# A change to a kernel

A Trainium2 kernel in raw Bass. Each change is traced through the code before it is run; then its result is given, and at the end why.

## The inputs

From the reference program:

~~~python
kernel_name = 'mk_flamingo_gated_d2_seqx_r4_1784e0'
~~~

The reference program's inputs, by name, type and shape:

~~~text
x: float32 [4, 512, 512]
itok_BxS_13_99985: int32 [4, 512]
ctx_2048: float32 [4, 512, 512]
g_xattn: float32 [2]
g_ffn: float32 [2]
L0_ffn_w_gate: float32 [2048, 512]
L0_ffn_w_up: float32 [2048, 512]
L0_ffn_w_down: float32 [512, 2048]
L1_xattn_gamma: float32 []
L1_ffn_gate_w: float32 [512, 64]
L1_ffn_bias: float32 [64]
L1_ffn_w_gate: float32 [64, 512, 192]
L1_ffn_w_up: float32 [64, 512, 192]
L1_ffn_w_down: float32 [64, 192, 512]
L1_ffn_ws_gate: float32 [512, 192]
L1_ffn_ws_up: float32 [512, 192]
L1_ffn_ws_down: float32 [192, 512]
~~~

## The kernel

This version passes the check below. Parts that the changes do not touch are left out, as marked.

~~~python
from contextlib import ExitStack, contextmanager
import numpy as np
import concourse.bass as bass
from concourse import mybir
F32 = mybir.dt.float32
BF16 = mybir.dt.bfloat16
FP8 = mybir.dt.float8e4
F32R = mybir.dt.float32r
I32 = mybir.dt.int32
I16 = mybir.dt.int16
ALU = mybir.AluOpType
ACT = mybir.ActivationFunctionType
AX = mybir.AxisListType
P = 128
D = 512
B, S = 4, 512
T = B * S
NT = T // P
KD = D // P
# ... lines 20 to 34 left out
HEADS = 8
DH = D // HEADS
# ... lines 37 to 41 left out
FR = F1 - P
ARENA_COLS = 14 * 1024
ROWS = T + CAP
RW = D + E1
def need(eng, sem, value):
    if isinstance(value, int) and value <= 0:
        return
    eng.wait_ge(sem, value)
def stand(eng):
    eng.nop(nofuse=True)
class Steps:
    def __init__(self, eng, sem, done=0):
        self.eng, self.sem, self.fixed = eng, sem, done
        self.turn, self.per = None, 0
    def link(self, ins, plain=False):
        ins.then_inc(self.sem, 1)
        self.fixed += 1
        self.eng.wait_ge(self.sem, self.fixed if self.turn is None else self.turn * self.per + self.fixed)
        if plain:
            stand(self.eng)
        return ins
    @contextmanager
    def loop(self, count, per):
        start = self.fixed
        with self.eng.Fori(0, count) as turn:
            self.turn, self.per = turn, per
            yield turn
            self.turn = None
        assert self.fixed - start == per, (self.fixed - start, per)
        self.fixed = start + count * per
def build(nc, x, ids, ctx, g_xattn, g_ffn, w_gate, w_up, w_down, gamma, gate_w, bias,
          ew_gate, ew_up, ew_down, sw_gate, sw_up, sw_down, out):
    x_v = x.rearrange("b (r p) d -> p (b r) d", p=P)
    ctx_v = ctx.rearrange("b (r p) d -> p (b r) d", p=P)
# ... lines 76 to 79 left out
    with ExitStack() as st:
        def sb(name, shape, dt=F32):
            return st.enter_context(nc.sbuf_tensor(name, shape, dt))
        def sem(name):
            return st.enter_context(nc.semaphore(name))
        chains = {}
        def steps(eng, name):
            if name not in chains:
                chains[name] = Steps(eng, sem(f"{name}_steps"))
            chains[name].eng = eng
            return chains[name]
        X = sb("X", [P, NT, D])
        CT = sb("CT", [P, B, KD, S])
        SLAB = sb("SLAB", [P, 48 * 256])
        XNT = sb("XNT", [P, KD, T])
        ident = sb("ident", [P, P])
# ... lines 96 to 100 left out
        tgate = sb("tgate", [P, 8])
        gam = sb("gam", [P, 1])
        stats = sb("stats", [P, NT, 6])
        mv = sb("mv", [P, NT, 2])
        rstd = sb("rstd", [P, NT])
# ... lines 106 to 108 left out
        place = ExitStack()
        whole = [place.enter_context(nc.sbuf_tensor("ARENA", [P, ARENA_COLS], F32))]
        used = [0]
        def arena(cols, dt=F32):
            a = whole[0][:, used[0]:used[0] + cols]
            used[0] += cols
            assert used[0] <= whole[0].shape[1], used[0]
            return a if dt is F32 else a.bitcast(dt)
# ... lines 117 to 120 left out
        def bank(n, m=1):
            return PS[:, 512 * n:512 * (n + m)]
# ... lines 123 to 150 left out
        with nc.Block() as block:
            @block.sync
            def _(sp):
                sp.dma_start(idi[0:NT, :], ids_v).then_inc(ids_in, 16)
                sp.dma_start(gates[:, 0:2], g_xattn.rearrange("(a n) -> a n", a=1).to_broadcast([P, 2])).then_inc(g_in, 16)
                sp.dma_start(gates[:, 2:4], g_ffn.rearrange("(a n) -> a n", a=1).to_broadcast([P, 2])).then_inc(g_in, 16)
                sp.dma_start(gam[:, :], gamma.rearrange("(a n) -> a n", a=1).to_broadcast([P, 1])).then_inc(g_in, 16)
                for g in range(4):
                    sp.dma_start(X[:, 4 * g:4 * g + 4, :], x_v[:, 4 * g:4 * g + 4, :]).then_inc(x_in[g], 16)
                for r in range(4):
                    sp.dma_start(cbuf[:, r, :], ctx_v[:, r, :]).then_inc(c_in[r], 16)
                with sp.Fori(1, B) as b:
                    for r in range(4):
                        sp.wait_ge(c_turned, b * 4 + (r - 3))
                        sp.dma_start(cbuf[:, r, :], ctx_v[:, bass.ds(b * 4 + r, 1), :]
                                     .rearrange("p a d -> p (a d)")).then_inc(c_in[r], 16)
            @block.gpsimd
            def _(pool):
# ... lines 169 to 183 left out
                def deviations(g):
# ... lines 185 to 187 left out
                    pool.tensor_tensor(rstd[:, four], rstd[:, four], neg_half[:, 0:1].to_broadcast([P, 4]), ALU.pow).then_inc(rstd_ready, 1)
# ... lines 189 to 207 left out
            def _(dve):
# ... lines 209 to 258 left out
                def normal_four(g):
                    dve.wait_ge(rstd_ready, g + 1)
                    for i in range(4 * g, 4 * g + 4):
                        need(dve, scattered[i % 8], 16 * (i // 8))
                        dve.tensor_scalar(hbuf[:, i % 8, :], X[:, i, :], mv[:, i, 0:1], rstd[:, i:i + 1],
                                          ALU.subtract, ALU.mult).then_inc(h_ready, 1)
# ... lines 265 to 284 left out
            def _(pe):
                pe.wait_ge(made, 1)
                pe.wait_ge(idf_ready, 1)
                pe.transpose(bank(0)[:, 0:NT], idf[0:NT, :], ident[0:NT, 0:NT]).then_inc(id_turned, 1)
# ... lines 289 to 305 left out
            def _(act):
                own = steps(act, "act")
                act.wait_ge(g_in, 48)
                own.link(act.activation(tgate[:, 0:4], gates[:, :], ACT.Tanh))
                own.link(act.activation(tgate[:, 4:5], tgate[:, 1:2], ACT.Copy, scale=gam[:, 0:1]))
                own.link(act.activation(tgate[:, 5:6], tgate[:, 2:3], ACT.Copy, scale=float(4 ** A_SHIFT)))
                with act.Fori(0, B) as b:
                    for r in range(4):
                        act.wait_ge(c_turned, b * 4 + (r + 1))
                        act.activation(CT[:, bass.ds(b, 1), :, r * P:(r + 1) * P].rearrange("p a k s -> p (a k) s"),
                                       bank(4 + r % 2).rearrange("p (k s) -> p k s", k=KD), ACT.Copy).then_inc(ct_out, 1)
# ... lines 317 to 353 left out
        def one(v, i):
            if isinstance(i, int):
                return v[:, i, :]
            return v[:, bass.ds(i, 1), :].rearrange("p a d -> p (a d)")
        def live(i, shift, low=0, high=NT):
            return not isinstance(i, int) or low <= i + shift < high
        def walk(eng, step, first, pairs, last):
            for j in range(first):
                step(j, j % 2)
            with eng.Fori(0, pairs) as turn:
                for par in range(2):
                    step(turn * 2 + (first + par), par)
            for j in range(first + 2 * pairs, last):
                step(j, j % 2)
        with nc.Block() as block:
            @block.sync
            def _(sp):
                def load_h(j, r):
                    sp.dma_start(hin[:, r, :], one(slot_in_v, j)).then_inc(h_in[r], 16)
                def load_w(n, par, c=None, r=None):
                    need(sp, wy_ready, n - 1)
                    sp.dma_start(wraw[:, par, 0:D], one(w_gate_v, n)).then_inc(w_in[par], 16)
                    sp.dma_start(wraw[:, par, D:2 * D], one(w_up_v, n)).then_inc(w_in[par], 16)
                    src = w_down_v[:, n // 4, n % 4, :] if c is None else \
                        w_down_v[:, bass.ds(c, 1), r, :].rearrange("p a d -> p (a d)")
                    sp.dma_start(wraw[:, par, 2 * D:3 * D], src).then_inc(w_in[par], 16)
                def store_y(j, par):
                    sp.wait_ge(y_out, j + 1)
                    sp.dma_start(one(slot_out_v, j), ysb[:, par, :]).then_inc(y_stored[par], 16)
# ... lines 383 to 417 left out
            def _(pe):
# ... lines 419 to 458 left out
                def step(j, par, r, count=None):
                    e_now, e_next = expert(j), expert(j + 1)
                    if not isinstance(j, int):
                        pe.wait_ge(h_in[r], count)
                    turn_h(j + 1, r)
                    turn_a(j, par)
                    z(j + 1, 1 - par, e_next)
                    y(j, par, e_now)
                    if not isinstance(j, int) or j < NT:
                        turn_w(j)
# ... lines 469 to 479 left out
            def _(act):
                def ht(j, par):
                    act.wait_ge(h_turned, j + 1)
                    need(act, z_done, j - 1)
                    act.activation(hT[:, par, :], bank(0), ACT.Copy).then_inc(ht_out, 1)
# ... lines 485 to 488 left out
                def at(j, par):
                    act.wait_ge(a_turned, j + 1)
                    need(act, y_done, j - 1)
                    act.activation(aT[:, par, :], bank(1), ACT.Copy).then_inc(at_out, 1)
                def y(j, par):
                    act.wait_ge(y_done, j + 1)
                    act.activation(ysb[:, par, :], bank(4 + par), ACT.Copy).then_inc(y_out, 1)
                def weights(n, c, r):
                    act.wait_ge(wq_turned, n + 1)
                    src = bank(6, 2).bitcast(BF16).rearrange("p (m k s) -> p m k s", m=4, k=KD)
                    cols = bass.ds(n * P, P) if not isinstance(n, int) else slice(n * P, n * P + P)
                    act.activation(WGT[:, :, cols], src[:, 0], ACT.Copy)
                    act.activation(WUT[:, :, cols], src[:, 1], ACT.Copy)
                    part = bass.ds(c * 4, 4) if not isinstance(c, int) else slice(4 * c, 4 * c + 4)
                    act.activation(WDT[:, part, r * P:(r + 1) * P], src[:, 2], ACT.Copy).then_inc(wq_out, 1)
                def step(j, q, turn=None):
                    par = q % 2
                    if live(j, 1, high=SLOTS):
                        ht(j + 1, 1 - par)
                    at(j, par)
                    if turn is not None:
                        weights(j - 1, turn if q else turn - 1, (q + 3) % 4)
                    elif 0 < j <= NT:
                        weights(j - 1, (j - 1) // 4, (j - 1) % 4)
                    if live(j, 1, high=SLOTS):
                        silu(j + 1, 1 - par)
                    if turn is None:
                        need(act, y_stored[par], 16 * (j // 2))
                    else:
                        act.wait_ge(y_stored[par], turn * 32 + 16 * (q // 2))
                    y(j, par)
# ... lines 520 to 529 left out
            def _(dve):
# ... lines 531 to 535 left out
                def scales(n, r, count=None):
# ... lines 537 to 540 left out
                    dve.tensor_scalar(winv[:, r, :].bitcast(I16), wm[:, r, :].bitcast(I16), -1.0, float(254 << 7),
                                      ALU.mult, ALU.add).then_inc(winv_ready, 1)
# ... lines 543 to 557 left out
                def step(j, q, count=None):
                    if live(j, 2):
                        scales(j + 2, (q + 2) % 4, count)
                    if live(j, 1):
                        sizes(j + 1, (q + 1) % 4)
                    if live(j, 0):
                        rounded_back(j, q % 4)
                    if live(j, 1, high=SLOTS):
                        product(j + 1, (q + 1) % 2)
# ... lines 567 to 578 left out
            def _(pool):
                def normal(n, r):
                    par = r % 2
                    pool.wait_ge(winv_ready, n + 1)
                    need(pool, wu_ready, n - 1)
                    stand(pool)
                    pool.tensor_tensor(blocks(wy[:, par, :]), blocks(wraw[:, par, :]), spread(winv[:, r, :]), ALU.mult).then_inc(wy_ready, 1)
                def push(n, par):
# ... lines 587 to 589 left out
                    pool.tensor_tensor(wu[:, par, :], ws[:, par, :], wy[:, par, :], ALU.add).then_inc(wu_ready, 1)
                def step(j, q):
                    if live(j, 2):
                        normal(j + 2, (q + 2) % 4)
                    if live(j, 1):
                        push(j + 1, (q + 1) % 2)
# ... lines 596 to 632 left out
        def part(a, i):
            return a[:, i:i + 1] if isinstance(i, int) else a[:, bass.ds(i, 1)]
        def flat(a, i, c):
            return a[:, i, c:c + 1] if isinstance(i, int) else a[:, bass.ds(i, 1), c:c + 1].rearrange("p a d -> p (a d)")
# ... lines 637 to 641 left out
        with nc.Block() as block:
            @block.gpsimd
            def _(pool):
# ... lines 645 to 670 left out
                def gather_four(g):
                    for i in range(4 * g, 4 * g + 4):
                        if g:
                            pool.wait_ge(yg_in[i % 4], 16 * g)
                        pool.indirect_dma_start(yg[:, i, :], None, slot_out,
                                                bass.IndirectOffsetOnAxis(ap=slot[:, i:i + 1], axis=0)).then_inc(yg_in[i % 4], 16)
# ... lines 677 to 682 left out
                def step(i, par):
                    if live(i, -1):
                        back_i(i - 1, 1, 1 - par)
                    if live(i, 1):
                        back_h(i + 1, 1 - par)
                    if live(i, 2):
                        deviation(i + 2, par)
                    if live(i, 0):
                        normal_i(i, 0, par)
                    if live(i, 2):
                        normal_h(i + 2)
                    if live(i, 0):
                        back_i(i, 0, par)
                        normal_i(i, 1, par)
# ... lines 697 to 706 left out
            def _(dve):
                own = steps(dve, "dve")
                def enter(i, r, count):
# ... lines 710 to 712 left out
                    own.link(dve.scalar_tensor_tensor(out=one(X, i), in0=one(yg, i), scalar=tgate[:, 0:1], in1=one(X, i),
                                                      op0=ALU.mult, op1=ALU.add), plain=True)
                    own.link(dve.bn_stats(st1[:, par, :], one(X, i)), plain=True)
                    dve.bn_aggr(mv1[:, par, :], st1[:, par, :]).then_inc(x1_ready, 1)
                def measure_h(i, par):
# ... lines 718 to 720 left out
                    own.link(dve.tensor_scalar(hn, one(X, i), mv1[:, par, 0:1], rs1[:, par:par + 1], ALU.subtract, ALU.mult))
                    own.link(dve.tensor_reduce(hmax, blocks(hn), AX.X, ALU.max, apply_absolute_value=True))
                    own.link(dve.tensor_scalar(hm[:, par, :].bitcast(I32), hmax.bitcast(I32), EXP_MASK, None, ALU.bitwise_and))
                    dve.tensor_scalar(hinv.bitcast(I32), hm[:, par, :].bitcast(I32), -1.0, MX_INV, ALU.mult, ALU.add).then_inc(hinv_ready, 1)
                def cast_h(i):
                    dve.wait_ge(hy_ready, i + 1)
                    need(dve, qh_ready, i)
                    stand(dve)
# ... lines 729 to 735 left out
                def measure_i(i, h, par):
# ... lines 737 to 739 left out
                    own.link(dve.tensor_reduce(imax, blocks(inter[:, par, h, :]), AX.X, ALU.max, apply_absolute_value=True))
                    own.link(dve.tensor_scalar(im[:, par, h, :].bitcast(I32), imax.bitcast(I32), EXP_MASK, None, ALU.bitwise_and))
                    dve.tensor_scalar(iinv[:, h, :].bitcast(I32), im[:, par, h, :].bitcast(I32), -1.0, MX_INV,
                                      ALU.mult, ALU.add).then_inc(iinv_ready, 1)
                def cast_i(i, h):
                    dve.wait_ge(iy_ready, i * 2 + (h + 1))
                    need(dve, iq_ready, i * 2 + (h - 1))
                    stand(dve)
                    dve.tensor_scalar(ic[:, h, :], iy[:, h, :], A_TOP, -A_TOP, ALU.min, ALU.max, saturate=False).then_inc(ic_ready, 1)
                def leave(i):
                    dve.wait_ge(down_done, i + 1)
                    own.link(dve.scalar_tensor_tensor(out=one(X, i), in0=bank(7), scalar=tgate[:, 5:6], in1=one(X, i),
                                                      op0=ALU.mult, op1=ALU.add), plain=True)
                    dve.bn_stats(one(stats, i), one(X, i)).then_inc(x2_ready, 1)
# ... lines 754 to 757 left out
                def step(i, par, r=None, count=None):
# ... lines 759 to 763 left out
                    if live(i, -2):
                        leave(i - 2)
# ... lines 766 to 780 left out
                with own.loop((NT - 4) // 4, 4 * 10) as turn:
# ... lines 782 to 785 left out
            @block.tensor
            def _(pe):
# ... lines 788 to 816 left out
                def step(i, par):
                    if live(i, 0):
                        gate_up(i, 0, par)
                        gate_up(i, 1, par)
                    if live(i, -1):
                        turn_i(i - 1, 0, 1 - par)
                    if live(i, 0):
                        gate_up(i, 2, par)
                        gate_up(i, 3, par)
                    if live(i, -1):
                        turn_i(i - 1, 1, 1 - par)
                    if live(i, 1):
                        turn_h(i + 1, 1 - par)
                    if live(i, -1):
                        down(i - 1)
                turn_h(0, 0)
                walk(pe, step, 2, (NT - 4) // 2, NT + 1)
            @block.scalar
            def _(act):
                def qt(i, par):
                    act.wait_ge(qh_turned, i + 1)
                    need(act, gu_done, i * 4 - 4)
                    act.activation(QT[:, par, :], bank(4).bitcast(BF16)[:, 0:D], ACT.Copy).then_inc(qt_out, 1)
                def silu(i, c):
                    act.wait_ge(gu_done, i * 4 + (c + 1))
                    need(act, inter_ready, i * 4 + (c - 1))
                    act.activation(gsil[:, c % 2, :], bank(c % 2), ACT.Silu, scale=float(2 ** A_SHIFT)).then_inc(gsil_ready, 1)
                def it(i, h):
                    act.wait_ge(it_turned, i * 2 + (h + 1))
                    need(act, down_done, i)
                    act.activation(IT[:, HI * h:HI * (h + 1)], bank(5 + h).bitcast(BF16), ACT.Copy).then_inc(it_out, 1)
                def step(i, par):
                    if live(i, 0):
                        silu(i, 0)
                        silu(i, 1)
                    if live(i, -1):
                        it(i - 1, 0)
                    if live(i, 0):
                        silu(i, 2)
                        silu(i, 3)
                    if live(i, 1):
                        qt(i + 1, 1 - par)
                    if live(i, -1):
# ... lines 860 to 892 stand in the diff
        ewd = [s[:, 2 * KD * F1:EW].rearrange("p (m d) -> p m d", m=2) for s in slabs]
        ew_gate_v = ew_gate.rearrange("e (p k) f -> p e (k f)", p=P)
        ew_up_v = ew_up.rearrange("e (p k) f -> p e (k f)", p=P)
        ew_down_v = ew_down.rearrange("e f d -> f e d")
        def hidden_product(pe, places, gate_up, part, rhs):
            for k in range(KD):
                for n in ((0,), (0, 1), (1,))[part]:
                    cols, dst = (slice(P, F1), places[part][n * FR:(n + 1) * FR]) if part == 1 else (slice(0, P), places[part])
                    last = pe.matmul(dst, gate_up[:, n, k, cols], rhs(k), start=(k == 0), stop=(k == KD - 1))
            return last
        def load_expert(sp, e, r):
            sp.dma_start(slabs[r][:, 0:KD * F1], one(ew_gate_v, e)).then_inc(ew_in[r], 16)
            sp.dma_start(slabs[r][:, KD * F1:2 * KD * F1], one(ew_up_v, e)).then_inc(ew_in[r], 16)
            sp.dma_start(ewd[r][:, 0, :], one(ew_down_v[0:P], e)).then_inc(ew_in[r], 16)
            sp.dma_start(ewd[r][0:FR, 1, :], one(ew_down_v[P:F1], e)).then_inc(ew_in[r], 16)
# ... lines 908 to 925 stand in the diff
                def deviations(tiles):
                    own.link(pool.tensor_scalar(rstd[:, tiles], mv[:, tiles, 1], EPS, None, ALU.add))
# ... lines 928 to 1135 stand in the diff
        sw_in, bias_in, zero2_set, spare_stored = sem("sw_in"), sem("bias_in"), sem("zero2_set"), sem("spare_stored")
        lg_done, lg_out, lg_turned, score_ready = sem("lg_done"), sem("lg_out"), sem("lg_turned"), sem("score_ready")
        rw_ready, rw_stored, key_ready, key_turned, key_out = (
            sem(n) for n in ("rw_ready", "rw_stored", "key_ready", "key_turned", "key_out"))
        list_ready, list_turned, idx_ready, iota2_set = sem("list_ready"), sem("list_turned"), sem("idx_ready"), sem("iota2_set")
        sgu_done, ssil_ready, ub_ready, hs_ready, sd_done, sh_ready, acc_ready = (
            sem(n) for n in ("sgu_done", "ssil_ready", "ub_ready", "hs_ready", "sd_done", "sh_ready", "acc_ready"))
        acc_stored = [sem(f"acc_stored{r}") for r in range(2)]
        place.close()
        place = st.enter_context(ExitStack())
        whole[0] = place.enter_context(nc.sbuf_tensor("ARENA5", [P, ARENA_COLS], F32))
        BIG = 1e30
        used[0] = 0
        NE = NT * E1
        wsgu = arena(2 * KD * F1).rearrange("p (n k f) -> p n k f", n=2, k=KD)
# ... lines 1151 to 1171 left out
        ct_flat = CT[:, :, :, :].rearrange("p b k s -> p (b k s)")
# ... lines 1173 to 1184 left out
        with nc.Block() as block:
            @block.sync
            def _(sp):
                sp.dma_start(gw, gate_w.rearrange("(p k) e -> p k e", k=KD)).then_inc(bias_in, 16)
                sp.dma_start(biasb, bias.rearrange("(a n) -> a n", a=1).to_broadcast([P, E1])).then_inc(bias_in, 16)
# ... lines 1190 to 1202 left out
                with sp.Fori(0, NT // 2) as turn:
                    for r in range(2):
                        sp.wait_ge(acc_ready, turn * 2 + (r + 1))
                        sp.dma_start(one(out_v, turn * 2 + r), accb[:, r, :]).then_inc(acc_stored[r], 16)
# ... lines 1207 to 1212 left out
            @block.gpsimd
            def _(pool):
                own = steps(pool, "pool")
# ... lines 1216 to 1220 left out
                for g in range(4):
                    four = slice(4 * g, 4 * g + 4)
                    pool.wait_ge(stats3_ready, g + 1)
                    own.link(pool.tensor_scalar(rstd[:, four], mv[:, four, 1], EPS, None, ALU.add))
                    pool.tensor_tensor(rstd[:, four], rstd[:, four], neg_half[:, 0:1].to_broadcast([P, 4]), ALU.pow).then_inc(rstd3_ready, 1)
                pool.wait_ge(spare_stored, 32)
                def chunk(g):
                    for m in range(2):
# ... lines 1229 to 1231 left out
                        rows_m = slice(0, (P, FR)[m])
                        pool.tensor_tensor(hs[rows_m, m, :], ssil[rows_m, m, :], ub[rows_m, m, :], ALU.mult).then_inc(hs_ready, 1)
                    for n in range(4):
# ... lines 1235 to 1237 left out
                        pool.tensor_tensor(accb[:, n % 2, :], one(X, i), sh[:, n % 2, :], ALU.add).then_inc(acc_ready, 1)
                chunk(0)
                with pool.Fori(1, GCH) as g:
                    chunk(g)
            @block.vector
            def _(dve):
                own = steps(dve, "dve")
                for i in range(NT):
                    last = dve.bn_aggr(mv[:, i, :], stats[:, i, :])
                    if i % 4 == 3:
                        last.then_inc(stats3_ready, 1)
                for i in range(NT):
# ... lines 1250 to 1254 left out
                    dve.tensor_scalar(xnb[:, i % 8, :], X[:, i, :], mv[:, i, 0:1], rstd[:, i:i + 1],
                                      ALU.subtract, ALU.mult).then_inc(xn_ready, 1)
                dve.wait_ge(bias_in, 32)
                def route(h):
                    first, count = NT // 2 * h, NT // 2
                    tiles = slice(first, first + count)
                    dve.wait_ge(score_ready, h + 1)
                    own.link(dve.tensor_tensor(sc_b[:, tiles], scores_sb[:, tiles], biasb.unsqueeze(1).to_broadcast([P, count, E1]), ALU.add))
# ... lines 1263 to 1265 left out
                    own.link(dve.tensor_reduce(g1, by_group, AX.X, ALU.max))
                    own.link(dve.tensor_tensor(tmp_group, by_group, spread(g1, PERG), ALU.is_equal))
                    own.link(dve.tensor_reduce(g2, tmp_group, AX.X, ALU.add))
                    own.link(dve.scalar_tensor_tensor(out=tmp_group, in0=tmp_group, scalar=-BIG, in1=by_group,
                                                      op0=ALU.mult, op1=ALU.add))
                    own.link(dve.tensor_reduce(g3, tmp_group, AX.X, ALU.max))
                    own.link(dve.tensor_scalar(g2, g2, 1.5, None, ALU.is_ge))
                    own.link(dve.tensor_tensor(g4, g1, g2, ALU.mult))
                    own.link(dve.tensor_scalar(g2, g2, -1.0, BIG, ALU.add, ALU.mult))
                    own.link(dve.tensor_tensor(g4, g4, g2, ALU.add))
                    own.link(dve.tensor_tensor(g3, g3, g4, ALU.max))
                    own.link(dve.memset(gext[:, tiles], BIG))
                    own.link(dve.tensor_tensor(gext[:, tiles, 0:GROUPS], gsm[:, 0, tiles], gsm[:, 2, tiles], ALU.add))
# ... lines 1279 to 1325 left out
            def _(pe):
# ... lines 1327 to 1397 left out
                pe.transpose(bank(3)[0:CAP, 0:E1], lists, ident[0:E1, 0:E1]).then_inc(list_turned, 1)
            @block.scalar
            def _(act):
                def columns_out(g):
                    for i in range(4 * g, 4 * g + 4):
                        act.wait_ge(xn_turned, i + 1)
                        act.activation(XNT[:, :, i * P:(i + 1) * P], bank(i % 2).rearrange("p (k s) -> p k s", k=KD), ACT.Copy).then_inc(xnt_out, 1)
                def logits_out(t):
                    act.wait_ge(lg_done, t + 1)
                    act.activation(lgb[:, t, :], bank(2), ACT.Copy).then_inc(lg_out, 1)
# ... lines 1408 to 1420 left out
                def shared_hidden(g, halves=(0, 1)):
                    for m in halves:
                        act.wait_ge(sgu_done, 2 * g + m + 1)
                        need(act, hs_ready, 2 * g)
                        if m == 0:
                            act.activation(ssil[:, 0, :], bank(0), ACT.Silu).then_inc(ssil_ready, 1)
                            act.activation(ub[:, 0, :], bank(1), ACT.Copy).then_inc(ub_ready, 1)
                        else:
                            act.activation(ssil[0:FR, 1, :], bank(6)[0:FR, :], ACT.Silu).then_inc(ssil_ready, 1)
                            act.activation(ub[0:FR, 1, :], bank(6)[FR:2 * FR, :], ACT.Copy).then_inc(ub_ready, 1)
                def shared_out(g):
                    for n in range(4):
# ... lines 1433 to 1435 left out
                        act.activation(sh[:, n % 2, :], bank(4 + i % 2), ACT.Copy, scale=tgate[:, 3:4]).then_inc(sh_ready, 1)
                def keys_out(h):
                    act.wait_ge(key_turned, h + 1)
                    act.activation(keys[:, h * T // 2:(h + 1) * T // 2], bank(2, 2)[0:E1, :], ACT.Copy).then_inc(key_out, 1)
# ... lines 1440 to 1464 left out
        with nc.Block() as block:
            @block.sync
            def _(sp):
                with sp.Fori(1, E1 // 4) as turn:
                    for r in range(4):
                        sp.wait_ge(y6_done, turn * 4 + (r - 3))
                        load_expert(sp, turn * 4 + r, r)
            @block.gpsimd
            def _(pool):
                def gather(e, r):
# ... lines 1475 to 1477 left out
                    pool.tensor_copy(cur[0:CAP, r:r + 1], part(idx[0:CAP, :], e)).then_inc(cur_ready, 1)
                    pool.wait_ge(cur_ready, gather_count(e))
                    stand(pool)
                    pool.indirect_dma_start(xg[0:CAP, r, :], None, rows,
                                            bass.IndirectOffsetOnAxis(ap=cur[0:CAP, r:r + 1], axis=0)).then_inc(g_in6[r], 16)
                def gather_count(e):
                    return e + 1 if isinstance(e, int) and e < 4 else e * 2 - 3
                def add(e, r):
                    need(pool, added, e * 16)
                    stand(pool)
                    pool.tensor_copy(cur[0:CAP, 4 + r:5 + r], part(idx[0:CAP, :], e)).then_inc(cur_ready, 1)
# ... lines 1489 to 1491 left out
                    pool.indirect_dma_start(out, bass.IndirectOffsetOnAxis(ap=cur[0:CAP, 4 + r:5 + r], axis=0),
                                            ob[0:CAP, r, :], None, compute_op=ALU.add).then_inc(added, 16)
# ... lines 1494 to 1508 left out
            def _(pe):
# ... lines 1510 to 1551 left out
            def _(act):
                def bt(e, par):
                    act.wait_ge(row_turned, e + 1)
                    need(act, gu6_done, e - 1)
                    act.activation(bT[:, par].rearrange("p k c -> p (k c)"), bank(par)[:, 0:KD * CAP], ACT.Copy).then_inc(bt_out, 1)
                def silu6(e, par):
# ... lines 1558 to 1560 left out
                    act.activation(uc[0:FR, par, :], bank(2 + par)[FR:2 * FR, CAP:2 * CAP], ACT.Copy).then_inc(sil6_ready, 1)
                def step(e, par):
                    bt(e + 2, par)
                    silu6(e + 1, 1 - par)
# ... lines 1565 to 1570 left out
            def _(dve):
# ... lines 1572 to 1620 left out
~~~

## The check

Each version is built for the chip and then run in the instruction-level simulator with its race detector on. The run must end, and the outputs must be finite and agree with the reference within bounds. A version can fail by a data race, a semaphore race, a deadlock, NaN or inf, wrong values, a read of memory that it has not written, or a refusal by the build. The simulator fills memory that was never written with NaN and refuses most reads of bytes that still belong to an earlier tile. The race detector takes semaphore waits and drains, with what follows from them, as order. Queue order serves between TensorE's matmuls and transposes, except in the row-tile case below; on another engine it does not order a compute instruction's write after an earlier compute instruction's read, whatever the distance. It also counts as data races, when nothing orders them, two engines on one PSUM bank and 32-partition quadrant, reads included; two matmuls from different row tiles of one tiling mode into one bank and quadrant; and two Pool instructions in which different Q7 cores both read or both write the same 16 partitions, the cores being counted from each operand's start partition. A wait on an engine's compute instruction covers its earlier compute instructions. Most reads of SBUF or PSUM bytes last written under another tensor's name are refused, padding included.

## Change 1, to the kernel above

~~~diff
--- before.py
+++ after.py
@@ -860,33 +860,30 @@
                         it(i - 1, 1)
                 qt(0, 0)
                 walk(act, step, 2, (NT - 4) // 2, NT + 1)
-        k_in = [sem(f"k_in{r}") for r in range(2)]
-        k_high_ready, k_low_ready, q_high_ready, q_low_ready = (
-            sem(n) for n in ("k_high_ready", "k_low_ready", "q_high_ready", "q_low_ready"))
-        stats2_ready, rstd2_ready, s_done, max_ready, e_ready, rec_ready, p_ready = (
-            sem(n) for n in ("stats2_ready", "rstd2_ready", "s_done", "max_ready", "e_ready", "rec_ready", "p_ready"))
-        p_turned, pt_out, vt_ready, pv_done, x3_ready = (
-            sem(n) for n in ("p_turned", "pt_out", "vt_ready", "pv_done", "x3_ready"))
+        k_in = [sem(f"k_in{r}") for r in range(4)]
+        stats2_ready, rstd2_ready, q_ready, s_done, max_ready, e_ready, rec_ready = (
+            sem(n) for n in ("stats2_ready", "rstd2_ready", "q_ready", "s_done", "max_ready", "e_ready", "rec_ready"))
+        p_turned, pt0_out, pt1_out, rec_spread, rec_out = (
+            sem(n) for n in ("p_turned", "pt0_out", "pt1_out", "rec_spread", "rec_out"))
+        pv_done, pv_scaled, x_added, x3_ready = (sem(n) for n in ("pv_done", "pv_scaled", "x_added", "x3_ready"))
         ew_in = [sem(f"ew_in{r}") for r in range(4)]
-        pp_ready = sem("pp_ready")
         place.close()
         place = ExitStack()
-        rounded = place.enter_context(nc.sbuf_tensor("ROUNDED", [P, 12 * D], F32R))
-        whole[0] = place.enter_context(nc.sbuf_tensor("ARENA4", [P, ARENA_COLS - 12 * D], F32))
+        whole[0] = place.enter_context(nc.sbuf_tensor("ARENA4", [P, ARENA_COLS], F32))
         used[0] = 0
-        k_high, k_low = (rounded[:, n * 4 * D:(n + 1) * 4 * D].rearrange("p (r h d) -> p r h d", r=2, h=2) for n in range(2))
-        q = rounded[:, 8 * D:12 * D].rearrange("p (h r d) -> p h r d", h=2, r=2)
-        k_raw = arena(4 * D).rearrange("p (r h d) -> p r h d", r=2, h=2)
-        qn = arena(D)
-        prob = arena(8 * D).rearrange("p (v c d) -> p v c d", v=4, c=2)
+        keys4 = arena(4 * D).rearrange("p (r d) -> p r d", r=4)
+        qn = arena(2 * D).rearrange("p (r d) -> p r d", r=2)
+        prob = arena(8 * D).rearrange("p (r h d) -> p r h d", r=4, h=2)
         PT = [[xnt_flat[:, (2 * h + r) * 4 * D:(2 * h + r + 1) * 4 * D].rearrange("p (k d) -> p k d", k=KD) for r in range(2)]
               for h in range(2)]
-        VT = arena(2 * D).rearrange("p (r k s) -> p r k s", r=2, k=KD)
-        nmax = arena(8).rearrange("p (v c) -> p v c", c=2)
-        esum = arena(8).rearrange("p (v c) -> p v c", c=2)
-        rec = arena(8).rearrange("p (v c) -> p v c", c=2)
-        ctx_h = ctx.rearrange("b (r h p) d -> p (b r) h d", h=2, p=DH)
+        nmax = arena(8).rearrange("p (r h) -> p r h", h=2)
+        esum = arena(16).rearrange("p (r h c) -> p r h c", r=2, h=2)
+        rec = arena(16).rearrange("p (r h c) -> p r h c", r=2, h=2)
+        rec_sb = arena(2 * D).rearrange("p (r d) -> p r d", r=2)
+        pv_sb = arena(2 * D).rearrange("p (r d) -> p r d", r=2)
         SCALE = 1.0 / DH ** 0.5
+        CH = D // P
+        STEPS4 = NT * CH
         EW = 2 * KD * F1 + 2 * D
         slabs = [SLAB[:, EW * r:EW * (r + 1)] for r in range(4)]
         ewgu = [s[:, 0:2 * KD * F1].rearrange("p (n k f) -> p n k f", n=2, k=KD) for s in slabs]
@@ -908,18 +905,13 @@
         with nc.Block() as block:
             @block.sync
             def _(sp):
-                def load_k(i, par):
-                    src = ctx_h[:, i] if isinstance(i, int) else ctx_h[:, bass.ds(i, 1)].rearrange("p a h d -> p (a h) d")
-                    for half in range(2):
-                        sp.dma_start(k_raw[half * DH:half * DH + DH, par], src).then_inc(k_in[par], 16)
-                load_k(0, 0)
-                load_k(1, 1)
+                for i in range(4):
+                    sp.dma_start(keys4[:, i, :], ctx_v[:, i, :]).then_inc(k_in[i], 16)
                 for r in range(4):
                     load_expert(sp, r, r)
-                with sp.Fori(1, NT // 2) as turn:
-                    for par in range(2):
-                        sp.wait_ge(k_low_ready, turn * 2 + (par - 1))
-                        load_k(turn * 2 + par, par)
+                for i in range(4, NT):
+                    sp.wait_ge(s_done, CH * (i - 3))
+                    sp.dma_start(keys4[:, i % 4, :], ctx_v[:, i, :]).then_inc(k_in[i % 4], 16)
             @block.gpsimd
             def _(pool):
                 own = steps(pool, "pool")
@@ -928,208 +920,144 @@
                     own.link(pool.tensor_tensor(rstd[:, tiles], rstd[:, tiles],
                                                 neg_half[:, 0:1].to_broadcast([P, tiles.stop - tiles.start]), ALU.pow))
                     pool.tensor_scalar(rstd[:, tiles], rstd[:, tiles], SCALE, None, ALU.mult).then_inc(rstd2_ready, 1)
-                def low_keys(i, par):
-                    pool.wait_ge(k_high_ready, i + 1)
-                    pool.tensor_tensor(k_low[:, par], k_raw[:, par], k_high[:, par].bitcast(F32), ALU.subtract).then_inc(k_low_ready, 1)
-                def low_queries(i, par):
-                    if isinstance(i, int) and i == 1:
-                        pool.wait_ge(rstd2_ready, 2)
-                    else:
-                        pool.wait_ge(pp_ready, i * 2 - 2)
-                    pool.wait_ge(q_high_ready, i + 1)
-                    for h in range(2):
-                        own_h, other = slice(h * DH, h * DH + DH), slice((1 - h) * DH, (1 - h) * DH + DH)
-                        pool.tensor_tensor(q[other, h, par, :], qn[own_h, :], q[own_h, h, par, :].bitcast(F32),
-                                           ALU.subtract).then_inc(q_low_ready, 1)
-                        pool.wait_ge(q_low_ready, i * 2 + (h + 1))
-                def normal(i, v):
-                    pool.wait_ge(rec_ready, i * 4 + (v + 1))
-                    stand(pool)
-                    for c in range(2):
-                        last = pool.tensor_tensor(prob[:, v, c, :], prob[:, v, c, :], rec[:, v, c:c + 1].to_broadcast([P, D]), ALU.mult)
-                    last.then_inc(pp_ready, 1)
-                def step(i, par):
-                    if live(i, -1):
-                        normal(i - 1, 3)
-                    if live(i, 1):
-                        low_queries(i + 1, 1 - par)
-                    if live(i, 0):
-                        normal(i, 1)
-                    if live(i, 1, low=2):
-                        low_keys(i + 1, 1 - par)
                 pool.wait_ge(stats2_ready, 1)
                 deviations(slice(0, 4))
-                low_keys(0, 0)
-                low_keys(1, 1)
                 pool.wait_ge(stats2_ready, 2)
                 deviations(slice(4, NT))
-                walk(pool, step, 2, (NT - 4) // 2, NT + 1)
+                for i in range(NT):
+                    pool.wait_ge(pv_scaled, i + 1)
+                    pool.tensor_tensor(X[:, i, :], X[:, i, :], pv_sb[:, i % 2, :], ALU.add).then_inc(x_added, 1)
             @block.vector
             def _(dve):
-                own = steps(dve, "dve")
                 for i in range(NT):
                     last = dve.bn_aggr(mv[:, i, :], stats[:, i, :])
                     if i in (3, NT - 1):
                         last.then_inc(stats2_ready, 1)
-                def high_keys(i, par):
-                    dve.wait_ge(k_in[par], i * 16 + (16 if par else 32) if not isinstance(i, int) else 32 * (i // 2 + 1))
-                    need(dve, s_done, i * 4 - 4)
-                    dve.tensor_scalar(k_high[:, par], k_raw[:, par], 1.0, None, ALU.mult).then_inc(k_high_ready, 1)
-                def queries(i, par):
-                    need(dve, q_low_ready, i * 2)
-                    own.link(dve.tensor_scalar(qn, one(X, i), flat(mv, i, 0), part(rstd, i), ALU.subtract, ALU.mult))
-                    need(dve, s_done, i * 4 - 4)
+                def queries(i):
+                    dve.wait_ge(rstd2_ready, 1 if i < 4 else 2)
+                    need(dve, s_done, CH * (i - 1))
+                    dve.tensor_scalar(qn[:, i % 2, :], X[:, i, :], mv[:, i, 0:1], rstd[:, i:i + 1],
+                                      ALU.subtract, ALU.mult).then_inc(q_ready, 1)
+                def largest(s):
+                    dve.wait_ge(s_done, s + 1)
+                    need(dve, e_ready, s - 3)
+                    dve.tensor_reduce(nmax[:, s % 4, :], bank(2 * (s % 2), 2).rearrange("p (h d) -> p h d", h=2), AX.X, ALU.max,
+                                      negate=True).then_inc(max_ready, 1)
+                def inverse(i):
+                    dve.wait_ge(e_ready, CH * i + CH)
+                    need(dve, rec_spread, i - 1)
+                    dve.reciprocal(rec[:, i % 2].rearrange("p h c -> p (h c)"),
+                                   esum[:, i % 2].rearrange("p h c -> p (h c)")).then_inc(rec_ready, 1)
+                def pt1(s):
+                    i, c = s // CH, s % CH
+                    dve.wait_ge(p_turned, 2 * s + 2)
+                    if c == 0:
+                        need(dve, pv_done, i - 1)
+                    dve.tensor_copy(PT[1][i % 2][:, :, c * P:(c + 1) * P],
+                                    bank(5).rearrange("p (k d) -> p k d", k=KD)).then_inc(pt1_out, 1)
+                def scaled(i):
+                    dve.wait_ge(pv_done, i + 1)
+                    dve.wait_ge(rec_out, i + 1)
+                    need(dve, x_added, i - 1)
+                    dve.tensor_tensor(pv_sb[:, i % 2, :], rec_sb[:, i % 2, :], bank(6 + i % 2), ALU.mult).then_inc(pv_scaled, 1)
+                def measured(i):
+                    dve.wait_ge(x_added, i + 1)
+                    dve.bn_stats(stats[:, i, :], X[:, i, :]).then_inc(x3_ready, 1)
+                queries(0)
+                for s in range(STEPS4 + 8):
+                    i, c = s // CH, s % CH
+                    if s < STEPS4:
+                        if c == 1 and i + 1 < NT:
+                            queries(i + 1)
+                        largest(s)
+                    if 2 <= s < STEPS4 + 2:
+                        pt1(s - 2)
+                    if c == 0 and 1 <= i <= NT:
+                        inverse(i - 1)
+                    if c == 2 and i >= 2 and i - 2 < NT:
+                        scaled(i - 2)
+                    if c == 3 and i >= 2 and i - 2 < NT:
+                        measured(i - 2)
+            @block.tensor
+            def _(pe):
+                def scores(s):
+                    i, c = s // CH, s % CH
+                    if c == 0:
+                        pe.wait_ge(k_in[i % 4], 16 * (i // 4) + 16)
+                        pe.wait_ge(q_ready, i + 1)
+                    need(pe, e_ready, s - 1)
                     for h in range(2):
                         rows_h = slice(h * DH, h * DH + DH)
-                        last = dve.tensor_scalar(q[rows_h, h, par, :], qn[rows_h, :], 1.0, None, ALU.mult)
-                    last.then_inc(q_high_ready, 1)
-                def largest(i, v):
-                    dve.wait_ge(s_done, i * 4 + (v + 1))
-                    dve.tensor_reduce(nmax[:, v, :], bank(2 * (v % 2), 2).rearrange("p (c d) -> p c d", c=2), AX.X, ALU.max,
-                                      negate=True).then_inc(max_ready, 1)
-                def inverse(i, v):
-                    dve.wait_ge(e_ready, i * 4 + (v + 1))
-                    dve.reciprocal(rec[:, v, :], esum[:, v, :]).then_inc(rec_ready, 1)
-                    if v % 2 == 0:
-                        dve.wait_ge(rec_ready, i * 4 + (v + 1))
-                        for c in range(2):
-                            last = dve.tensor_scalar(prob[:, v, c, :], prob[:, v, c, :], rec[:, v, c:c + 1], None, ALU.mult)
-                        last.then_inc(p_ready, 1)
-                def leave(i):
-                    dve.wait_ge(pv_done, i + 1)
-                    own.link(dve.scalar_tensor_tensor(out=one(X, i), in0=bank(6), scalar=tgate[:, 4:5], in1=one(X, i),
-                                                      op0=ALU.mult, op1=ALU.add), plain=True)
-                    dve.bn_stats(one(stats, i), one(X, i)).then_inc(x3_ready, 1)
-                def step(i, par):
-                    if live(i, 1):
-                        queries(i + 1, 1 - par)
-                    if live(i, -1):
-                        inverse(i - 1, 3)
-                    if live(i, 0):
-                        largest(i, 0)
-                        largest(i, 1)
-                        inverse(i, 0)
-                    if live(i, -2):
-                        leave(i - 2)
-                    if live(i, 0):
-                        largest(i, 2)
-                        inverse(i, 1)
-                    if live(i, 1, low=2):
-                        high_keys(i + 1, 1 - par)
-                    if live(i, 0):
-                        largest(i, 3)
-                        inverse(i, 2)
-                high_keys(0, 0)
-                high_keys(1, 1)
-                dve.wait_ge(rstd2_ready, 1)
-                queries(0, 0)
-                dve.wait_ge(q_high_ready, 1)
-                for h in range(2):
-                    own_h, other = slice(h * DH, h * DH + DH), slice((1 - h) * DH, (1 - h) * DH + DH)
-                    dve.tensor_tensor(q[other, h, 0, :], qn[own_h, :], q[own_h, h, 0, :].bitcast(F32),
-                                      ALU.subtract).then_inc(q_low_ready, 1)
-                step(0, 0)
-                step(1, 1)
-                dve.wait_ge(rstd2_ready, 2)
-                with own.loop((NT - 4) // 2, 2 * 2) as turn:
-                    for par in range(2):
-                        step(turn * 2 + (par + 2), par)
-                for i in range(NT - 2, NT + 2):
-                    step(i, i % 2)
-            @block.tensor
-            def _(pe):
-                def scores(i, v, par):
-                    need(pe, e_ready, i * 4 + (v - 1))
-                    for c in range(2):
-                        col = (v % 2) * 2 + c
-                        for n, keys_part in enumerate((k_high, k_low)):
-                            last = pe.matmul(bank(2 * (v % 2) + c), q[:, v // 2, par, col * P:(col + 1) * P],
-                                             keys_part[:, par, v // 2, :], start=(n == 0), stop=(n == 1))
+                        last = pe.matmul(bank(2 * (s % 2) + h), qn[rows_h, i % 2, c * P:(c + 1) * P], keys4[rows_h, i % 4, :],
+                                         start=True, stop=True)
                     last.then_inc(s_done, 1)
-                def turn_p(i, v):
-                    if v % 2 == 0:
-                        pe.wait_ge(p_ready, i * 2 + (v // 2 + 1))
-                    else:
-                        pe.wait_ge(pp_ready, i * 2 + (v // 2 + 1))
-                    need(pe, pt_out, i * 4 + v)
-                    for k in range(KD):
-                        for c in range(2):
-                            at = bank(4, 2)[:, (2 * k + c) * P:(2 * k + c + 1) * P]
-                            last = pe.transpose(at, prob[:, v, c, k * P:(k + 1) * P], ident[:, :])
-                    last.then_inc(p_turned, 1)
-                def values(i, par, half):
-                    if half == 0:
-                        pe.wait_ge(pt_out, i * 4 + 4)
-                        pe.wait_ge(vt_ready, i + 1)
-                        need(pe, x3_ready, i)
-                    for k in range(2 * half, 2 * half + 2):
+                def turn_p(s):
+                    pe.wait_ge(e_ready, s + 1)
+                    for h, out_before in enumerate((pt0_out, pt1_out)):
+                        need(pe, out_before, s)
+                        if h == 0:
+                            need(pe, rec_out, (s + 2 - 3) // CH)
+                        for k in range(KD):
+                            last = pe.transpose(bank(4 + h)[:, k * P:(k + 1) * P], prob[:, s % 4, h, k * P:(k + 1) * P], ident[:, :])
+                        last.then_inc(p_turned, 1)
+                def spread_rec(i):
+                    pe.wait_ge(rec_ready, i + 1)
+                    pe.wait_ge(pt0_out, CH * (i + 1) + 1)
+                    for c in range(CH):
                         for h in range(2):
-                            last = pe.matmul(bank(6)[h * DH:h * DH + DH, :], VT[:, par, k, h * DH:h * DH + DH], PT[h][par][:, k, :],
-                                             start=(k == 0), stop=(k == KD - 1))
-                    if half == 1:
+                            last = pe.matmul(bank(4)[h * DH:h * DH + DH, c * P:(c + 1) * P],
+                                             rec[:, i % 2, h, c:c + 1].to_broadcast([P, DH]), ident[:, :], start=True, stop=True)
+                    last.then_inc(rec_spread, 1)
+                def values(i, k):
+                    if k == 0:
+                        pe.wait_ge(pt0_out, CH * i + CH)
+                        pe.wait_ge(pt1_out, CH * i + CH)
+                        need(pe, pv_scaled, i - 1)
+                    b, r = i // 4, i % 4
+                    for h in range(2):
+                        last = pe.matmul(bank(6 + i % 2)[h * DH:h * DH + DH, :], CT[:, b, k, r * P + h * DH:r * P + h * DH + DH],
+                                         PT[h][i % 2][:, k, :], start=(k == 0), stop=(k == KD - 1))
+                    if k == KD - 1:
                         last.then_inc(pv_done, 1)
-                def step(i, par):
-                    if live(i, 0):
-                        pe.wait_ge(k_low_ready, i + 1)
-                        pe.wait_ge(q_low_ready, i * 2 + 2)
-                        scores(i, 0, par)
-                        scores(i, 1, par)
-                    if live(i, -1):
-                        turn_p(i - 1, 2)
-                        turn_p(i - 1, 3)
-                    if live(i, 0):
-                        scores(i, 2, par)
-                        turn_p(i, 0)
-                    if live(i, -1):
-                        values(i - 1, 1 - par, 0)
-                    if live(i, 0):
-                        scores(i, 3, par)
-                    if live(i, -1):
-                        values(i - 1, 1 - par, 1)
-                    if live(i, 0):
-                        turn_p(i, 1)
-                walk(pe, step, 2, (NT - 4) // 2, NT + 1)
+                for s in range(STEPS4 + 6):
+                    if s < STEPS4:
+                        scores(s)
+                    if 2 <= s < STEPS4 + 2:
+                        turn_p(s - 2)
+                    if s >= 6:
+                        values((s - 6) // CH, (s - 6) % CH)
+                    if s % CH == 2 and s >= CH:
+                        spread_rec(s // CH - 1)
             @block.scalar
             def _(act):
-                def exps(i, v):
-                    act.wait_ge(max_ready, i * 4 + (v + 1))
-                    need(act, p_turned, i * 4 + (v - 3))
-                    for c in range(2):
-                        last = act.activation(prob[:, v, c, :], bank(2 * (v % 2) + c), ACT.Exp, bias=nmax[:, v, c:c + 1],
-                                              accum_out=esum[:, v, c:c + 1])
+                def exps(s):
+                    i, c = s // CH, s % CH
+                    act.wait_ge(max_ready, s + 1)
+                    need(act, p_turned, 2 * (s - 4) + 2)
+                    if c == 0:
+                        need(act, rec_ready, i - 1)
+                    for h in range(2):
+                        last = act.activation(prob[:, s % 4, h, :], bank(2 * (s % 2) + h), ACT.Exp, bias=nmax[:, s % 4, h:h + 1],
+                                              accum_out=esum[:, i % 2, h, c:c + 1])
                     last.then_inc(e_ready, 1)
-                def pt(i, v, par):
-                    act.wait_ge(p_turned, i * 4 + (v + 1))
-                    if v == 0:
+                def pt0(s):
+                    i, c = s // CH, s % CH
+                    act.wait_ge(p_turned, 2 * s + 1)
+                    if c == 0:
                         need(act, pv_done, i - 1)
-                    cols = slice((v % 2) * 2 * P, (v % 2) * 2 * P + 2 * P)
-                    act.activation(PT[v // 2][par][:, :, cols], bank(4, 2).rearrange("p (k d) -> p k d", k=KD), ACT.Copy).then_inc(pt_out, 1)
-                def vt(i, b, r):
-                    need(act, pv_done, i - 1)
-                    src = CT[:, b, :, r * P:(r + 1) * P] if isinstance(b, int) else \
-                        CT[:, bass.ds(b, 1), :, r * P:(r + 1) * P].rearrange("p a k s -> p (a k) s")
-                    act.activation(VT[:, r % 2], src, ACT.Copy).then_inc(vt_ready, 1)
-                def step(i, b, r):
-                    if live(i, -1):
-                        pt(i - 1, 2, 1 - r % 2)
-                    if live(i, 0):
-                        exps(i, 0)
-                    if live(i, -1):
-                        pt(i - 1, 3, 1 - r % 2)
-                    if live(i, 0):
-                        exps(i, 1)
-                        vt(i, b, r)
-                        pt(i, 0, r % 2)
-                        exps(i, 2)
-                        exps(i, 3)
-                        pt(i, 1, r % 2)
-                step(0, 0, 0)
-                step(1, 0, 1)
-                with act.Fori(0, 3) as b:
-                    for n in range(4):
-                        step(b * 4 + (n + 2), b if n < 2 else b + 1, (n + 2) % 4)
-                for i in range(NT - 2, NT + 1):
-                    step(i, i // 4, i % 4)
+                    act.activation(PT[0][i % 2][:, :, c * P:(c + 1) * P], bank(4).rearrange("p (k d) -> p k d", k=KD),
+                                   ACT.Copy).then_inc(pt0_out, 1)
+                def rec_rows(i):
+                    act.wait_ge(rec_spread, i + 1)
+                    need(act, pv_scaled, i - 1)
+                    act.activation(rec_sb[:, i % 2, :], bank(4), ACT.Copy, scale=tgate[:, 4:5]).then_inc(rec_out, 1)
+                for s in range(STEPS4 + 3):
+                    if 2 <= s < STEPS4 + 2:
+                        pt0(s - 2)
+                    if s % CH == 3 and s >= CH:
+                        rec_rows(s // CH - 1)
+                    if s < STEPS4:
+                        exps(s)
         stats3_ready, rstd3_ready, xn_ready, xn_turned, xnt_out = (
             sem(n) for n in ("stats3_ready", "rstd3_ready", "xn_ready", "xn_turned", "xnt_out"))
         xn_stored = [sem(f"xn_stored{r}") for r in range(4)]
~~~

### Trace

1. Inventory of the diff, in order.
- Semaphores: `k_in` goes to 4; new are `q_ready`, `pt0_out`, `pt1_out`, `rec_spread`, `rec_out`, `pv_scaled`, `x_added`. The high/low split semaphores, `p_ready`, `pp_ready`, `pt_out`, `vt_ready` go.
- Memory: `ROUNDED` goes. `ARENA4` is whole and holds `keys4`, `qn`, `prob`, `nmax`, `esum`, `rec`, `rec_sb`, `pv_sb`. `PT` stays on `xnt_flat`.
- Sync: 16 key loads, slot `i % 4`.
- Pool: only rstd, then `X += pv_sb`.
- DVE: `queries`, `largest`, `inverse`, `pt1`, `scaled`, `measured`.
- PE: `scores` (banks 0-3), `turn_p` (banks 4, 5), `spread_rec` (bank 4), `values` (banks 6, 7).
- ACT: `exps`, `pt0` (bank 4), `rec_rows` (bank 4).

2. Space. The arena takes 2048 + 1024 + 4096 + 8 + 16 + 16 + 1024 + 1024 = 9256 columns of 14336. `ARENA4` equals the former sum of `ROUNDED` and `ARENA4`, so the footprint does not grow. The four PT slots take 4 × 2048 = 8192 columns, exactly KD·T of `XNT`.

3. Key loads. NT = 2048/128 = 16 and CH = 4. Load i=4 waits `s_done` ≥ 4, which is all of tile 0; i=15 waits 48, the end of tile 11. Each reuses the slot of tile i-4. PE waits `16 * (i // 4) + 16`: 16 for i=0, 32 for i=4, 64 for i=15. One load per slot is in flight, so the partial-completion hazard that the Trainium skill describes on its DMA page for shared semaphores does not arise.

4. Queries. `queries(i)` needs `s_done` ≥ 4(i-1), the end of tile i-2, which last read `qn[i % 2]`. `rstd` columns 0-3 are covered by `rstd2_ready` 1 and the rest by 2. `mv` written by the same engine is covered through `stats2_ready` and Pool's reply. Nothing open here.

5. Scores. K=64 at rows 0 and 64 makes two row tiles. Do they meet in one bank? h=0 writes bank `2 * (s % 2)`, h=1 the next one, so each bank always sees the same row tile. Reuse of banks waits `e_ready` ≥ s-1, which is `exps(s-2)` finished, and `exps` follows `largest` through `max_ready`. fp32 operands on both sides; output is 512 fp32, one bank.

6. Exps. `prob[s % 4]` is reused after `p_turned` ≥ 2(s-4)+2, both transposed halves of s-4. `esum[i % 2]` is reused after `rec_ready` ≥ i-1. `nmax` slot s%4 is rewritten after `e_ready` ≥ s-3. All three counts match their readers.

7. Spreading the reciprocals. `rec[:, i % 2, h, c:c + 1].to_broadcast([P, DH])` as stationary against `ident` gives rec[j] on 64 rows. Each chunk uses `start=True` and nothing accumulates; the PSUM page of the Trainium skill says that flag clears bits, not data, so earlier chunks keep their values. The arithmetic holds: pv · rec · tgate[4] is what is added to X.

8. Bank 4 has two users, the h=0 transposes and `spread_rec`. Does the protocol between PE and ACT terminate? PE order in a step is `scores(s)`, `turn_p(s-2)`, `values`, `spread_rec`. ACT order in a step is `pt0(s-2)`, `rec_rows`, `exps(s)`.
PE s=6: `turn_p(4)` needs `rec_out` ≥ (4+2-3)//4 = 0, which is skipped, then `values(0, 0)`, then `spread_rec(0)`, which waits `rec_ready` ≥ 1 and `pt0_out` ≥ 5. ACT s=6 issues `pt0(4)`, making `pt0_out` 5, then `exps(6)`. DVE at s=4 issues `inverse(0)`. So `rec_spread` reaches 1.

9. The next trip, s=7.
PE: `scores(7)` goes out once `e_ready` ≥ 6. Then `turn_p(5)`: `e_ready` ≥ 6 is met, `need(pe, out_before, s)` with `pt0_out` ≥ 5 is met, and `need(pe, rec_out, (s + 2 - 3) // CH)` gives (5+2-3)//4 = 1. PE therefore waits for `rec_out` ≥ 1 before any transpose of s=5.
ACT: the first call of step 7 is `pt0(5)`, with `act.wait_ge(p_turned, 2 * s + 1)` = 11. `p_turned` stands at 10 after `turn_p(0..4)`; the eleventh increment is the h=0 half of `turn_p(5)`. Only after `pt0(5)` does ACT reach `rec_rows(0)`, the sole source of `rec_out`.
So PE waits on `rec_out` from ACT, ACT waits on `p_turned` from PE, and both queues are in order.

10. Could anything else release it? `rec_out` is incremented only in `rec_rows`; `p_turned` only in `turn_p`. With `s % CH == 3`, `rec_rows(0)` falls in ACT step 7, and within the step the code puts the `pt0` branch first. Step 6 holds no `rec_rows`. The cycle is closed on every schedule.

11. The tail, for completeness. `spread_rec(15)` comes at s=66 and waits `pt0_out` ≥ 4·16+1 = 65, while `pt0` runs for 0..63 and gives 64. ACT's `range(STEPS4 + 3)` ends at 66, so `rec_rows(15)`, due at 67, is never issued, though `scaled(15)` waits `rec_out` ≥ 16. Both ends would also hang.

12. Remaining places, briefly. `values` reuses bank 6 + i%2 after `pv_scaled` ≥ i-1; `PT` slots wait `pv_done` ≥ i-1; `rec_sb` and `pv_sb` wait `pv_scaled` and `x_added` ≥ i-1. `scaled` has one PSUM input, legal on VectorE; Pool's add touches SBUF only. No race is found up to s=7, and no operand is seen that the build must refuse.

13. Weighing. The cycle at step 7 is certain and is met early in the attention block, before any output of it is complete. The tail faults are behind it. The forecast is a hang: PE in `turn_p(5)` on `rec_out`, ACT in `pt0(5)` on `p_turned`.

Verdict before the run: it deadlocks (chance of passing: 2 in 100).

### Result

The version deadlocked.

~~~text
DeadlockException: Deadlock detected!
simulate(): machine quiescent with 44 timeline(s) still parked — deadlock:
  core 0 I-4486: parked on SemWait { wait: SyncWait { sync_type: semaphore, id: 190, ant_name: Some("s_done"), wait_mode: sem_ge_imm, wait_value: Some(12), wait_reg: None }, receive_overhead_ns: 0 }
  core 0 I-4520: parked on SemWait { wait: SyncWait { sync_type: semaphore, id: 200, ant_name: Some("pv_scaled"), wait_mode: sem_ge_imm, wait_value: Some(1), wait_reg: None }, receive_overhead_ns: 35 }
  core 0 I-4609: parked on SemWait { wait: SyncWait { sync_type: semaphore, id: 194, ant_name: Some("p_turned"), wait_mode: sem_ge_imm, wait_value: Some(12), wait_reg: None }, receive_overhead_ns: 7 }
[cut]
~~~

## Trying a fix

Step 9 found the cycle, step 11 the tail. In the message, cut after three waits, `p_turned` 12 is DVE's `pt1(5)`, `s_done` 12 Sync's load 6, `pv_scaled` 1 Pool's first add. `rec_rows` must precede `pt0`; both tail counts need mending.

~~~diff
--- before.py
+++ after.py
@@ -1003,5 +1003,5 @@
                 def spread_rec(i):
                     pe.wait_ge(rec_ready, i + 1)
-                    pe.wait_ge(pt0_out, CH * (i + 1) + 1)
+                    pe.wait_ge(pt0_out, min(CH * (i + 1) + 1, STEPS4))
                     for c in range(CH):
                         for h in range(2):
@@ -1052,9 +1052,9 @@
                     need(act, pv_scaled, i - 1)
                     act.activation(rec_sb[:, i % 2, :], bank(4), ACT.Copy, scale=tgate[:, 4:5]).then_inc(rec_out, 1)
-                for s in range(STEPS4 + 3):
+                for s in range(STEPS4 + 4):
+                    if s % CH == 3 and s >= CH:
+                        rec_rows(s // CH - 1)
                     if 2 <= s < STEPS4 + 2:
                         pt0(s - 2)
-                    if s % CH == 3 and s >= CH:
-                        rec_rows(s // CH - 1)
                     if s < STEPS4:
                         exps(s)
~~~

At step 7 ACT now runs `rec_rows(0)` first; its `rec_spread` comes from PE step 6, so `turn_p(5)` gets `rec_out` 1 and `pt0(5)` follows. At the end `spread_rec(15)` waits for 64, which `pt0(63)` supplies, and step 67 issues `rec_rows(15)`. The risk lies in code that has never run: `rec_rows`, `scaled`, Pool's add and `measured`. Their counts and bank 4's hand-overs agree, so a pass is likely. Chance of passing: 86 in 100.

The patched version passed the check.

The run confirms that the patched version ends, without a reported race and with values within bounds; it was not run on a chip. `rec_rows`, `scaled`, Pool's add and `measured` have now run. The patch cures the fault and gives up no part of the change: bank 4 already required `rec_rows` before the next `pt0`. No run tested the reordering, the longer range or the `min` alone. The printed code shows no further place to mend.

## Why change 1 failed

The rule comes from the code: two in-order queues that share a buffer must take its uses in one order. PE puts `spread_rec` between two `turn_p` calls on bank 4, so ACT has to drain them in that order. Before the change, banks 4 and 5 took transposes only, and `pt` drained them in PE's order; reciprocals never passed through PSUM. A chip would hang too, since the Trainium skill's page on debugging hangs names unsatisfiable semaphore waits as a cause.

The trace in hindsight. The forecast was right, and steps 9 and 10 decided it. Step 11's second fault is real by the arithmetic; the failing run never got there, and the patched version mends both halves of it. The pass settles, for the simulator only, step 5's row tiles, step 7's chunked bank 4 and step 12's operands. Steps 9 and 10 rested on no left-out lines; step 2 took `xnt_flat` to be a view of `XNT`, and the line that defines it is left out.

To carry over. When a software-pipelined schedule lets two producers share one buffer, such as a PSUM bank, write each engine's calls for the first step where both appear, and check that the call releasing the buffer precedes the call that waits for its next contents. Then run the last tile, comparing look-ahead wait values and loop ranges with the total increments.
